# An added opening transfer on the sync queue: a routed-result DRAM block into the weight staging buffer, with its own semaphore

A Trainium2 kernel in raw Bass, reviewed for correctness before it was run.

## The reference

~~~python
import numpy as np
import jax
import jax.numpy as jnp
def _softmax(x, axis=-1):
    return jax.nn.softmax(x, axis=axis)
def _gelu(x):
    return jax.nn.gelu(x, approximate=True)
def _silu(x):
    return jax.nn.silu(x)
def _sigmoid(x):
    return jax.nn.sigmoid(x)
def _layernorm(x, axis=-1, eps=1e-05):
    m = jnp.mean(x, axis=axis, keepdims=True)
    v = jnp.var(x, axis=axis, keepdims=True)
    return (x - m) / jnp.sqrt(v + eps)
def _scatter_add(tgt, idx, src, axis=0):
    return tgt.at[idx].add(src)
def _segment_sum(src, seg, n):
    return jax.ops.segment_sum(src, seg, n)
kernel_name = 'mk_recurrent_d1_jaxref_r4_5720d6'
def setup_inputs(seed: int=0):
    np.random.seed(seed)
    _w = jnp.asarray
    def _L0_attn_setup():
        import jax, jax.numpy as jnp
        import numpy as np
        D_MODEL = 256
        D_STATE = 16
        LN_EPS = 1e-05
        def _layernorm(x, w, b):
            mu = jnp.mean(x, axis=-1, keepdims=True)
            var = jnp.mean(jnp.square(x - mu), axis=-1, keepdims=True)
            return (x - mu) * jax.lax.rsqrt(var + LN_EPS) * w + b
        key = jax.random.key(seed)
        ks = jax.random.split(key, 12)
        B, S, D, N = (8, 1024, D_MODEL, D_STATE)
        sD = 1.0 / np.sqrt(D)
        sN = 1.0 / np.sqrt(N)
        return {'x': jax.random.normal(ks[0], (B, S, D), dtype=jnp.float32), 'Ws': jax.random.uniform(ks[1], (N, D), jnp.float32, -sD, sD), 'bs': jax.random.uniform(ks[2], (N,), jnp.float32, -sD, sD), 'Wi': jax.random.uniform(ks[3], (N, D), jnp.float32, -sD, sD), 'bi': jax.random.uniform(ks[4], (N,), jnp.float32, -sD, sD), 'Wo': jax.random.uniform(ks[5], (D, N), jnp.float32, -sN, sN), 'bo': jax.random.uniform(ks[6], (D,), jnp.float32, -sN, sN), 'Wg': jax.random.uniform(ks[7], (D, D), jnp.float32, -sD, sD), 'bg': jax.random.uniform(ks[8], (D,), jnp.float32, -sD, sD), 'ln_w': jnp.ones((D,), jnp.float32), 'ln_b': jnp.zeros((D,), jnp.float32), 'A': jax.random.normal(ks[9], (N, N), dtype=jnp.float32) * 0.01}
    _L0_attn_in = _L0_attn_setup()
    def _L0_ffn_setup():
        import jax, jax.numpy as jnp
        import numpy as np
        from jax import lax
        DIM = 256
        INTER = 128
        N_EXPERTS = 16
        TOPK = 4
        ROUTE_SCALE = 2.5
        VOCAB = 8000
        def _silu_and_mul(gu):
            gate, up = jnp.split(gu, 2, axis=-1)
            return jax.nn.silu(gate) * up
        key = jax.random.key(seed)
        ks = jax.random.split(key, 8)
        x = jax.random.normal(ks[0], (2, 128, DIM), dtype=jnp.float32)
        input_ids = jax.random.randint(ks[1], (2, 128), 0, VOCAB)
        s = 0.02
        gate_w = jax.random.normal(ks[2], (N_EXPERTS, DIM), dtype=jnp.float32) * s
        gate_b = jax.random.normal(ks[3], (N_EXPERTS,), dtype=jnp.float32) * s
        w13 = jax.random.normal(ks[4], (N_EXPERTS, 2 * INTER, DIM), dtype=jnp.float32) * s
        w2 = jax.random.normal(ks[5], (N_EXPERTS, DIM, INTER), dtype=jnp.float32) * s
        w13_s = jax.random.normal(ks[6], (2 * INTER, DIM), dtype=jnp.float32) * s
        w2_s = jax.random.normal(ks[7], (DIM, INTER), dtype=jnp.float32) * s
        return {'x': x, 'input_ids': input_ids, 'gate_w': gate_w, 'gate_b': gate_b, 'w13': w13, 'w2': w2, 'w13_s': w13_s, 'w2_s': w2_s}
    _L0_ffn_in = _L0_ffn_setup()
    _d = {'L0_attn_x': _L0_attn_in['x'], 'L0_attn_Ws': _L0_attn_in['Ws'], 'L0_attn_bs': _L0_attn_in['bs'], 'L0_attn_Wi': _L0_attn_in['Wi'], 'L0_attn_bi': _L0_attn_in['bi'], 'L0_attn_Wo': _L0_attn_in['Wo'], 'L0_attn_bo': _L0_attn_in['bo'], 'L0_attn_Wg': _L0_attn_in['Wg'], 'L0_attn_bg': _L0_attn_in['bg'], 'L0_attn_ln_w': _L0_attn_in['ln_w'], 'L0_attn_ln_b': _L0_attn_in['ln_b'], 'L0_attn_A': _L0_attn_in['A'], 'L0_ffn_input_ids': _L0_ffn_in['input_ids'], 'L0_ffn_gate_w': _L0_ffn_in['gate_w'], 'L0_ffn_gate_b': _L0_ffn_in['gate_b'], 'L0_ffn_w13': _L0_ffn_in['w13'], 'L0_ffn_w2': _L0_ffn_in['w2'], 'L0_ffn_w13_s': _L0_ffn_in['w13_s'], 'L0_ffn_w2_s': _L0_ffn_in['w2_s']}
    _x0 = _d['L0_attn_x']
    _d['L0_attn_x'] = jax.random.normal(jax.random.fold_in(jax.random.key(seed), 1), (2, 2048, 256), dtype=_x0.dtype)
    del _x0
    return _d
def reference(L0_attn_x, L0_attn_Ws, L0_attn_bs, L0_attn_Wi, L0_attn_bi, L0_attn_Wo, L0_attn_bo, L0_attn_Wg, L0_attn_bg, L0_attn_ln_w, L0_attn_ln_b, L0_attn_A, L0_ffn_input_ids, L0_ffn_gate_w, L0_ffn_gate_b, L0_ffn_w13, L0_ffn_w2, L0_ffn_w13_s, L0_ffn_w2_s):
    def _L0_attn_ref(x, Ws, bs, Wi, bi, Wo, bo, Wg, bg, ln_w, ln_b, A):
        import jax, jax.numpy as jnp
        import numpy as np
        D_MODEL = 256
        D_STATE = 16
        LN_EPS = 1e-05
        def _layernorm(x, w, b):
            mu = jnp.mean(x, axis=-1, keepdims=True)
            var = jnp.mean(jnp.square(x - mu), axis=-1, keepdims=True)
            return (x - mu) * jax.lax.rsqrt(var + LN_EPS) * w + b
        B, S, D = x.shape
        residual = x
        xn = _layernorm(x, ln_w, ln_b)
        u = jnp.einsum('bsd,nd->bsn', xn, Ws) + bs + jnp.einsum('bsd,nd->bsn', xn, Wi) + bi
        h0 = jnp.zeros((B, A.shape[0]), x.dtype)
        def step(h, u_t):
            h = jnp.tanh(h @ A.T + u_t)
            return (h, h)
        _, H = jax.lax.scan(step, h0, jnp.swapaxes(u, 0, 1))
        H = jnp.swapaxes(H, 0, 1)
        out = jnp.einsum('bsn,dn->bsd', H, Wo) + bo
        gate = jax.nn.sigmoid(jnp.einsum('bsd,ed->bse', xn, Wg) + bg)
        return out * gate + residual
    def _L0_ffn_ref(x, input_ids, gate_w, gate_b, w13, w2, w13_s, w2_s):
        import jax, jax.numpy as jnp
        import numpy as np
        from jax import lax
        DIM = 256
        INTER = 128
        N_EXPERTS = 16
        TOPK = 4
        ROUTE_SCALE = 2.5
        VOCAB = 8000
        def _silu_and_mul(gu):
            gate, up = jnp.split(gu, 2, axis=-1)
            return jax.nn.silu(gate) * up
        B, S, D = x.shape
        xt = x.reshape(-1, D)
        T = xt.shape[0]
        scores = jax.nn.sigmoid(xt.astype(jnp.float32) @ gate_w.T)
        biased = scores + gate_b
        _, idx = lax.top_k(biased, TOPK)
        w = jnp.take_along_axis(scores, idx, axis=-1)
        w = w / jnp.sum(w, axis=-1, keepdims=True)
        w = w * ROUTE_SCALE
        comb = jnp.zeros((T, N_EXPERTS), jnp.float32)
        comb = comb.at[jnp.arange(T)[:, None], idx].add(w)
        comb = comb.astype(x.dtype)
        def expert_body(y, args):
            w13_e, w2_e, c_e = args
            h = _silu_and_mul(xt @ w13_e.T)
            return (y + c_e[:, None] * (h @ w2_e.T), None)
        y, _ = lax.scan(expert_body, jnp.zeros_like(xt), (w13, w2, comb.T))
        y = y + _silu_and_mul(xt @ w13_s.T) @ w2_s.T
        return y.astype(x.dtype).reshape(B, S, D)
    x = L0_attn_x
    xn = _layernorm(x, axis=-1)
    s = _L0_attn_ref(xn, L0_attn_Ws, L0_attn_bs, L0_attn_Wi, L0_attn_bi, L0_attn_Wo, L0_attn_bo, L0_attn_Wg, L0_attn_bg, L0_attn_ln_w, L0_attn_ln_b, L0_attn_A)
    g = _silu(_L0_ffn_ref(xn, L0_ffn_input_ids, L0_ffn_gate_w, L0_ffn_gate_b, L0_ffn_w13, L0_ffn_w2, L0_ffn_w13_s, L0_ffn_w2_s))
    x = x + s * g
    return x
_drawn_inputs = setup_inputs
def setup_inputs(seed=0):
    import zlib
    import numpy as np
    out = dict(_drawn_inputs(seed))
    spreads = {'L0_attn_ln_w': (1.0, 0.6), 'L0_attn_ln_b': (0.0, 0.8)}
    factors = {'L0_attn_Ws': 8.0,
     'L0_attn_bs': 8.0,
     'L0_attn_Wi': 8.0,
     'L0_attn_bi': 8.0,
     'L0_attn_Wo': 8.0,
     'L0_attn_bo': 8.0,
     'L0_attn_Wg': 8.0,
     'L0_attn_bg': 8.0,
     'L0_attn_A': 8.0,
     'L0_ffn_gate_w': 8.0,
     'L0_ffn_gate_b': 8.0,
     'L0_ffn_w13': 7.447,
     'L0_ffn_w2': 7.402,
     'L0_ffn_w13_s': 8.0,
     'L0_ffn_w2_s': 8.0}
    for name, (base, spread) in spreads.items():
        noise = np.random.default_rng([zlib.crc32(name.encode()), seed]).standard_normal(out[name].shape)
        drawn = base * np.exp(spread * noise) if base else spread * noise
        out[name] = jnp.asarray(drawn.astype(out[name].dtype))
    for name, factor in factors.items():
        out[name] = (out[name] * factor).astype(out[name].dtype)
    return out
~~~

## The kernel before

This version passed the check below.

Parts that the change does not touch are left out, as marked.

~~~python
import concourse.bass as bass
from concourse import mybir
from contextlib import ExitStack
import numpy as np
def recurrent_gated_moe(nc: bass.Bass, x, w13t, w2t, router_wt, router_b, gate_wt, gate_b_row, state_wt, input_wt,
                        state_b, input_b, rec_at, out_wt, out_b_row, ln_w, ln_b, out, x_parts_dram, y_dram, ys_dram):
    f32, f16, bf16, i32, u32 = (mybir.dt.float32, mybir.dt.float16, mybir.dt.bfloat16, mybir.dt.int32,
                                mybir.dt.uint32)
    ALU, ACT, AX = mybir.AluOpType, mybir.ActivationFunctionType, mybir.AxisListType
    P = 128
    T, D = x.shape
    KD = D // P
    NT = T // P
    E = router_wt.shape[2]
    N = rec_at.shape[0]
    F = w2t.shape[0]
    TOPK = 4
    ROUTE_SCALE = 2.5
    EPS = 1e-5
    BT = 4
    NB = NT // BT
    BW = BT * P
    G = P // N
    L = 16
    C = BW // L
    SEQS = 2
    XS, WS = 16.0, 64.0
    DESCALE = 1.0 / (XS * WS)
    NBLK = T * TOPK // P + E
    NPAIR = NBLK // 2
    USED = (T * TOPK + E * (P - 1)) // P
    WG, W2 = KD * 2 * F, D
    WE = 2 * WG + 2 * W2
    STAGES = 4
    SPLIT3 = ((0, 0), (0, 1), (1, 0))
    SLOTS = 3
    ctx = ExitStack()
    with ctx:
        def sb(name, shape, dt=f32):
            return ctx.enter_context(nc.sbuf_tensor(name, shape, dt))
        def sem(name):
            return ctx.enter_context(nc.semaphore(name))
        x_sb = sb("x_sb", [P, NT, D])
        mix_sb = sb("mix_sb", [P, NT, D])
        w_all = sb("w_all", [P, E, WE], f16)
        w_shared = sb("w_shared", [P, WE], f16)
        w_stage = sb("w_stage", [P, STAGES, WG + W2])
        xT = sb("xT", [P, 2, KD, T], f16)
        xn_f = sb("xn_f", [P, BT, D])
        xn_parts = sb("xn_parts", [P, 2, BT, 2, D], f16)
        zn_f = sb("zn_f", [P, BT, D])
        zn_parts = sb("zn_parts", [P, BT, 2, D], f16)
        zT = sb("zT", [P, 2, KD, BW], f16)
        mean_var = sb("mean_var", [P, NT, 2])
        var2 = sb("var2", [P, 2, NT])
        root2 = sb("root2", [P, 2, NT])
        xn_bias = sb("xn_bias", [P, NT])
        xn_scale = sb("xn_scale", [P, NT])
        newton = sb("newton", [P, 2, NT])
        rstd2 = sb("rstd2", [P, 2, NT])
        ident_f = sb("ident_f", [P, P])
        ident_h = sb("ident_h", [P, P], f16)
        shift_f = sb("shift_f", [P, P])
        before_h = sb("before_h", [P, P], f16)
        ones_h = sb("ones_h", [P, P], f16)
        tri_h = sb("tri_h", [E, 2, E], f16)
        ones_col = sb("ones_col", [P, 1])
        ones_row3 = sb("ones_row3", [3, P], bf16)
        lnw_sb = sb("lnw_sb", [P, KD])
        lnb_sb = sb("lnb_sb", [P, KD])
        router_f = sb("router_f", [P, KD, E])
        router_p = sb("router_p", [P, 2, KD, E], f16)
        router_bias = sb("router_bias", [P, E])
        gate_p = sb("gate_p", [P, 2, KD, D], f16)
        state_pad = sb("state_pad", [P, 2, KD, 2 * P - N], f16)
        sbias = sb("sbias", [P, 2])
        state_bias = sb("state_bias", [P, 1])
        rec_bd = sb("rec_bd", [P, P])
        bias_rows = sb("bias_rows", [3, 2, D], bf16)
        u_sb = sb("u_sb", [P, C, L])
        H = [sb(f"H{i}", [P, C, L]) for i in range(2)]
        H_p = sb("H_p", [P, 2, C, L], f16)
        start = [sb(f"start{i}", [P, C]) for i in range(2)]
        differ = sb("differ", [P, C])
        differ_max = sb("differ_max", [P, 1])
        flag = sb("flag", [1, 1], i32)
        topk_w = sb("topk_w", [P, NT, TOPK])
        token_of = sb("token_of", [P, NBLK], u32)
        row_of = sb("row_of", [P, NBLK], u32)
        expert_of = sb("expert_of", [1, NBLK], i32)
        hT_sb = sb("hT_sb", [P, 2, 2, 2, P], f16)
        h_parts = sb("h_parts", [P, 2, 2, 2, F], f16)
        iota_blk = sb("iota_blk", [P, NBLK], f16)
        scratch, at = mix_sb[:, :, :].rearrange("p n d -> p (n d)"), [0]
        def scratch_of(width, pattern=None, dt=f32, rows=P, **dims):
            v = scratch[0:rows, at[0]:at[0] + width]
            at[0] += width
            assert at[0] <= NT * D
            v = v if dt is f32 else v.bitcast(dt)
            return v.rearrange(pattern, **dims) if pattern else v
        iota_4 = scratch_of(NBLK * TOPK // 2, "p (s k) -> p s k", dt=f16, k=TOPK)
        scores = scratch_of(NT * E, "p (n e) -> p n e", e=E)
        idx_h = scratch_of(NT * TOPK // 2, "p (n k) -> p n k", dt=f16, k=TOPK)
        chosen = scratch_of(TOPK * NT * E // 2, "p (n k e) -> p n k e", dt=f16, k=TOPK, e=E)
        chosen_any = scratch_of(NT * E // 2, "p (n e) -> p n e", dt=f16, e=E)
        chosen_2 = scratch_of(2 * BT * E, "p (n k e) -> p n k e", dt=f16, n=2 * BT, k=2)
        chosen_group = scratch_of(E // 2, dt=f16)
        chosen_before = scratch_of((NB // 2 + 1) * E // 2, "p (b e) -> p b e", dt=f16, e=E)
        slot_e = scratch_of(NT * E, "p (n e) -> p n e", e=E)
        slot_f = scratch_of(NT * TOPK, "p (n k) -> p n k", k=TOPK)
        slot_i = scratch_of(NT * TOPK, dt=i32)
        part_i = scratch_of(2 * NT * TOPK, "p (i n) -> p i n", dt=i32, i=2)
        slot_lo = scratch_of(NT * TOPK // 2, "p (n k) -> p n k", dt=f16, k=TOPK)
        entry_h = scratch_of(NT * TOPK // 2, "p (n k) -> p n k", dt=f16, k=TOPK)
        slot_hi = scratch_of(NT * TOPK // 2, "p (n k) -> p n k", dt=f16, k=TOPK)
        entry = scratch_of(NT * TOPK, "p (n k) -> p n k", k=TOPK)
        norm = scratch_of(NT)
        count_i = scratch_of(2, dt=i32)
        nblk_f = scratch_of(1)
        nblk_h = scratch_of(P // 2, dt=f16)
        blk_end = scratch_of(1)
        blk_start = scratch_of(E)
        ended = scratch_of(NBLK)
        pad_row = scratch_of(NBLK)
        stats = scratch_of(NT * 6, "p (n i) -> p n i", i=6)
        empty = scratch_of(NBLK)
        rows_f = scratch_of(NBLK)
        rows_i = scratch_of(NBLK, dt=i32)
        picked_at = at[0]
        biased = scratch_of(NT * E, "p (n e) -> p n e", e=E)
        top8 = scratch_of(NT * 8, "p (n e) -> p n e", e=8)
        idx8 = scratch_of(NT * 8, "p (n e) -> p n e", dt=u32, e=8)
        at[0] = picked_at
        picked = scratch_of(NT * TOPK * E, "p (n k e) -> p n k e", k=TOPK, e=E)
        at[0] = picked_at
        HOT_RING = 5
        lo_hot = scratch_of(HOT_RING * TOPK * P // 2, "p (r s k) -> p r s k", dt=f16, r=HOT_RING, k=TOPK)
        hi_hot = scratch_of(HOT_RING * TOPK * NBLK // 2, "p (r s k) -> p r s k", dt=f16, r=HOT_RING, k=TOPK)
        stage = [w_stage[:, i, :] for i in range(STAGES)]
        stages, used = w_stage[:, :, :].rearrange("p s w -> p (s w)"), [0]
        def stage_of(width, pattern=None, **dims):
            v = stages[:, used[0]:used[0] + width]
            used[0] += width
            assert used[0] <= STAGES * (WG + W2)
            return v.rearrange(pattern, **dims) if pattern else v
        gate_f = stage_of(KD * D, "p (k d) -> p k d", k=KD)
        state_f = stage_of(2 * KD * N, "p (i k n) -> p i k n", i=2, k=KD)
        state_rep = stage_of(KD * G * N, "p (k g n) -> p k g n", k=KD, g=G)
        state_sum = stage_of(KD * N, "p (k n) -> p k n", k=KD)
        state_w = stage_of(KD * N, "p (k n) -> p k n", k=KD)
        bias_in = stage_of(2 * D, "p (b d) -> p b d", b=2)[0:1]
        bias_f = stage_of(2 * D, "p (b d) -> p b d", b=2)[0:1]
        bias_part = stage_of(3 * D)[0:1].bitcast(bf16).rearrange("p (j b d) -> p j b d", j=3, b=2)
        sh_silu = xn_parts[:, 0, 0:2, :, :].rearrange("p b i d -> p (b i d)").bitcast(f32)
        sh_h = xn_parts[:, 0, 2:4, :, :].rearrange("p b i d -> p (b i d)").bitcast(f32)
        sh_parts = xn_parts[:, 1, 0:2, :, :].rearrange("p b i d -> p b (i d)")
        sh_y = xn_f[:, :, :].rearrange("p (s b) d -> p s b d", s=2)
        PW = 2 * 2 * D
        xg_T = xn_parts[:, 0, :, :, :].rearrange("p b i d -> p (b i d)").rearrange("p (s w) -> p s w", w=PW)
        silu_sb = xn_parts[:, 1, 0:2, :, :].rearrange("p b i d -> p (b i d)").bitcast(f32)\
            .rearrange("p (s b f) -> p s b f", s=2, b=2)
        h_sb = xn_parts[:, 1, 2:4, :, :].rearrange("p b i d -> p (b i d)").bitcast(f32)\
            .rearrange("p (s b f) -> p s b f", s=2, b=2)
        XG_RING, YS_RING = 7, 5
        xT_flat = xT[:, :, :, :].rearrange("p i k t -> p (i k t)")
        x_ring = xT_flat[:, 0:XG_RING * PW].rearrange("p (r b w) -> p r b w", r=XG_RING, b=2)
        y_at = XG_RING * PW
        y_ring = xT_flat[:, y_at:y_at + YS_RING * 4 * D].bitcast(f32).rearrange("p (r b d) -> p r b d", r=YS_RING, b=2)
        o_at = y_at + YS_RING * 4 * D
        outw_p = xT_flat[:, o_at:o_at + 2 * G * D].rearrange("p (i g d) -> p i g d", i=2, g=G)
        outw_c = zn_f[:, 0, :].bitcast(f16).rearrange("p (i d) -> p i d", i=2)
        FIN_RING, FT = 4, 2
        w_flat = w_all[:, :, :].rearrange("p e w -> p (e w)")
        fin_size = 2 * FIN_RING * FT * TOPK * D
        fin_y = w_flat[:, 0:fin_size].bitcast(f32).rearrange("p (r n k d) -> p r n k d", r=FIN_RING, n=FT, k=TOPK)
        fin_sum = w_flat[:, fin_size:fin_size + fin_size // TOPK].bitcast(f32)\
            .rearrange("p (r n d) -> p r n d", r=FIN_RING, n=FT)
        bank = [ctx.enter_context(nc.psum_tensor(f"bank{i}", [P, 512], f32)) for i in range(8)]
        XL = 4
        NQ, SB, GT = 4, NT // 4, 2 * BT
        NG = NT // GT
        ORDER_E = (E, *range(E))
        ROW_SHIFT, ROW_BASE = 13, 127 << 10
        MID = P - N
        PASSES = T // SEQS // L - 1
        AHEAD, LAG, VL = XG_RING - 2, 4, 8
        NF = NT // FT
        TP = [bank[0], bank[1]]
        ROUTE, RANK = [bank[2], bank[7]], bank[3]
        SG, SU, SY = bank[4], bank[5], [bank[0], bank[1]]
        SMALL, TABLE = bank[6], bank[7]
        U, GATE = bank[6], bank[7]
        SP = [bank[6], bank[7]]
        GU, HT, YP = [bank[2], bank[3]], bank[4], bank[5]
        x_view = x.rearrange("(n p) d -> p n d", p=P)
        xp_view = x_parts_dram.rearrange("(n p) (i d) -> p n i d", p=P, i=2)
        ysh_view = ys_dram.rearrange("(n p) d -> p n d", p=P)
        y_view = y_dram[0:T * TOPK, :].rearrange("(n p k) d -> p n k d", p=P, k=TOPK)
        o_view = out.rearrange("(n p) d -> p n d", p=P)
        iota_e = iota_blk[:, 0:E]
        scores_flat = scores[:, :, :].rearrange("p n e -> p (n e)")
        Hv = [H_p[:, i, :, :].rearrange("p c j -> p (c j)") for i in range(2)]
        room = [stages, zT[:, :, :, :].rearrange("p i k t -> p (i k t)").bitcast(f32),
                zn_parts[:, :, :, :].rearrange("p b i d -> p (b i d)").bitcast(f32)]
        room = [v.rearrange("p (n d) -> p n d", d=D) for v in room]
        shared_early = [(v, i) for v in room for i in range(v.shape[1])]
        EARLY = len(shared_early)
        x_in = [sem(f"x_in{n}") for n in range(0, NT, XL)]
        router_in, rb_in, lnw_in, lnb_in = sem("router_in"), sem("rb_in"), sem("lnw_in"), sem("lnb_in")
        sb_in, ib_in, rec_in = sem("sb_in"), sem("ib_in"), sem("rec_in")
        w13_in = [sem(f"w13_in{i}") for i in range(STAGES)]
        w2_in = [sem(f"w2_in{i}") for i in range(STAGES)]
        xp_out = [sem(f"x_parts_out{i}") for i in range(2)]
        sy_out = [sem(f"shared_y_out{i}") for i in range(2)]
        gate_in, state_in, input_in = sem("gate_in"), sem("state_in"), sem("input_in")
        gb_in, ob_in, br_in = sem("gb_in"), sem("ob_in"), sem("bias_rows_in")
        xg_in = [sem(f"x_gathered{i}") for i in range(XG_RING)]
        ys_out = [sem(f"y_scattered{i}") for i in range(YS_RING)]
        early_in, outw_in, outw_placed = sem("shared_back"), sem("outw_in"), sem("outw_placed")
        y_in = [sem(f"y_in{i}") for i in range(FIN_RING)]
        out_stored = [sem(f"out_stored{i}") for i in range(FIN_RING)]
        zeroed, diagonal, shifted = sem("zeroed"), sem("diagonal"), sem("shifted")
        ones_set, before_set, tri_set, iota_set = sem("ones_set"), sem("before_set"), sem("tri_set"), sem("iota_set")
        x_lo, w_lo, sh_lo = sem("x_lo"), sem("w_lo"), sem("sh_lo")
        product, summed = sem("product"), sem("summed")
        router_split, bn_done, bn_agg, var_done = sem("router_split"), sem("bn_done"), sem("bn_agg"), sem("var_done")
        entry_done, rstd_done, x_normed, xT_lo = sem("entry_done"), sem("rstd_done"), sem("x_normed"), sem("xT_lo")
        choose_step, any_done, before_done = sem("choose_step"), sem("any_done"), sem("before_done")
        sh_hidden, blocks_step, slots_step = sem("sh_hidden"), sem("blocks_step"), sem("slots_step")
        hot_made, lo_made, table_made, weights_step = sem("hot_made"), sem("lo_made"), sem("table_made"), sem("weights_step")
        rows_held = sem("rows_held")
        state_step, state_bias_step, gate_bias_step = sem("state_step"), sem("state_bias_step"), sem("gate_bias_step")
        gate_w_step, z_normed, z_lo_done, zT_lo = sem("gate_w_step"), sem("z_normed"), sem("z_lo_done"), sem("zT_lo")
        scan_carry, flag_step, outw_step, state_scale = sem("scan_carry"), sem("flag_step"), sem("outw_step"), sem("state_scale")
        h_lo_state, mix_gated, mix_done = sem("h_lo_state"), sem("mix_gated"), sem("mix_done")
        pair_xT, pair_hidden, pair_lo, pair_hT, combined = (sem("pair_xT"), sem("pair_hidden"), sem("pair_lo"),
                                                            sem("pair_hT"), sem("combined"))
        root_done, x_hi, xT_hi, scored = sem("root_done"), sem("x_hi"), sem("xT_hi"), sem("scored")
        w_scaled, w_hi, sh_silu_done, sh_hi, sh_y_done = (sem("w_scaled"), sem("w_hi"), sem("sh_silu_done"), sem("sh_hi"),
                                                          sem("sh_y_done"))
        z_hi_done, zT_hi, gate_done, u_made, tanh_done = (sem("z_hi_done"), sem("zT_hi"), sem("gate_done"), sem("u_made"),
                                                          sem("tanh_done"))
        h_hi_state, q_done, pair_silu, pair_hi, pair_y, silu_done = (sem("h_hi_state"), sem("q_done"), sem("pair_silu"),
                                                                     sem("pair_hi"), sem("pair_y"), sem("silu_done"))
        x_t, logits, ranked = sem("x_t"), sem("logits"), sem("ranked")
        sh_up_g, sh_up_u, sh_down = sem("sh_up_g"), sem("sh_up_u"), sem("sh_down")
        blocks_mm, table_mm, state_b_mm, gate_b_mm = sem("blocks_mm"), sem("table_mm"), sem("state_b_mm"), sem("gate_b_mm")
        z_t, u_mm, gate_mm, scan_mm, flag_mm, mix_mm = (sem("z_t"), sem("u_mm"), sem("gate_mm"), sem("scan_mm"),
                                                        sem("flag_mm"), sem("mix_mm"))
        pair_t, pair_gu, pair_ht, pair_down = sem("pair_t"), sem("pair_gu"), sem("pair_ht"), sem("pair_down")
        fb_sum, fb_state, fb_next, fb_copied, fb_end_act, fb_end_dve = (
            sem(f"fb_{k}") for k in ("sum", "state", "next", "copied", "end_act", "end_dve"))
        def take(eng, s):
            eng.wait_ge(s, 1)
            eng.sem_inc(s, -1)
        def differs(eng):
            eng.wait_ge(flag_step, 3)
            return eng.value_load(flag[0:1, 0:1], min_val=0, max_val=P * C)
        Z0, ZB, U_SLOT = 25, 11, 110
        SCAN0 = [U_SLOT + 3, U_SLOT + 3 + 25]
        CHECK, FALLBACK, PARTS, MIX0 = 164, 168, 169, 172
        def scan_place(slot):
            for p in range(2):
                at_ = slot - SCAN0[p]
                if 0 <= at_ < 24 and at_ % 3 < 2:
                    return p, at_ // 3 * 2 + at_ % 3
            return None
        def z_place(slot, offset, first, batches=NB):
            b, r_ = divmod(slot - first - offset, ZB)
            return b if r_ == 0 and 0 <= b < batches else None
        x_bank, z_bank = {0: 0, 1: 1}, {}
        for n in range(NPAIR + 1):
            if n + 2 < NPAIR:
                x_bank[n + 2] = (len(x_bank) + len(z_bank)) % 2
            for slot in range(SLOTS * n, SLOTS * n + SLOTS):
                for part in range(2):
                    b = 0 if slot == 22 + part else z_place(slot, 8 + part, Z0, NB - 1)
                    if b is not None:
                        z_bank[len(z_bank)] = (len(x_bank) + len(z_bank)) % 2
        def gathered(n):
            return 16 * sum(min(2, USED - 2 * m) for m in range(n % XG_RING, n + 1, XG_RING))
        def scattered(n):
            return 16 * sum(min(2, USED - 2 * m) for m in range(n % YS_RING, n + 1, YS_RING))
        def landed(i):
            return 16 * sum(1 + (m * FT >= EARLY) for m in range(i % FIN_RING, i + 1, FIN_RING))
        block = ctx.enter_context(nc.Block())
        @block.sync
        def _(eng):
            for n in range(0, NT, XL):
                eng.dma_start(x_sb[:, n:n + XL, :], x_view[:, n:n + XL, :]).then_inc(x_in[n // XL], 16)
            eng.wait_ge(zeroed, 4)
            for g in range(G):
                eng.dma_start(rec_bd[g * N:(g + 1) * N, g * N:(g + 1) * N], rec_at).then_inc(rec_in, 16)
            def load_weights(n):
                e_idx, i = ORDER_E[n], n % STAGES
                if n >= STAGES:
                    eng.wait_ge(w_lo, 2 * (n - STAGES + 1))
                eng.dma_start(stage[i][:, 0:WG], w13t[:, e_idx, :]).then_inc(w13_in[i], 16)
                eng.dma_start(stage[i][:, WG:WG + W2], w2t[:, e_idx, :]).then_inc(w2_in[i], 16)
            def store_parts(b):
                eng.wait_ge(x_lo, b + 1)
                eng.dma_start(xp_view[:, b * BT:(b + 1) * BT, :, :], xn_parts[:, b % 2, :, :, :]).then_inc(xp_out[b % 2], 16)
            def store_shared(b):
                for half in range(2):
                    eng.wait_ge(sh_y_done, 2 * b + half + 1)
                    eng.dma_start(ysh_view[:, b * BT + half * 2:b * BT + half * 2 + 2, :],
                                  sh_y[:, half, :, :]).then_inc(sy_out[half], 16)
            for n in range(STAGES):
                load_weights(n)
            for b in range(NB):
                store_parts(b)
                load_weights(b + STAGES)
            store_shared(0)
            store_shared(1)
            for n in range(NT):
                b = 2 + n // 5
                if n % 5 == 1 and 2 < b <= NB:
                    store_shared(b - 1)
                if n % 3 == 0 and NB + n // 3 + STAGES <= E:
                    load_weights(NB + n // 3 + STAGES)
            eng.wait_ge(w_lo, 2 * (E + 1))
            eng.dma_start(gate_f, gate_wt).then_inc(gate_in, 16)
            eng.dma_start(state_f[:, 0, :, :], state_wt).then_inc(state_in, 16)
            eng.dma_start(state_f[:, 1, :, :], input_wt).then_inc(input_in, 16)
            eng.dma_start(bias_in[:, 0, :], gate_b_row).then_inc(gb_in, 16)
            eng.dma_start(bias_in[:, 1, :], out_b_row).then_inc(ob_in, 16)
            for j in range(3):
                eng.wait_ge(gate_bias_step, 4 + 2 * j)
                eng.dma_start(bias_rows[j:j + 1, :, :], bias_part[:, j, :, :]).then_inc(br_in, 16)
            eng.wait_ge(gate_w_step, KD + 2)
            eng.wait_ge(state_bias_step, 2)
            eng.wait_ge(br_in, 48)
            eng.wait_ge(gate_mm, 2 * NB)
            eng.wait_ge(z_lo_done, NB)
            for half in range(2):
                eng.wait_ge(sy_out[half], 16 * NB)
            first = 0
            for v in room:
                eng.dma_start(v, ysh_view[:, first:first + v.shape[1], :]).then_inc(early_in, 16)
                first += v.shape[1]
            eng.dma_start(zn_f[:, 1, :], out_wt).then_inc(outw_in, 16)
            eng.wait_ge(outw_step, 3)
            for g in range(G):
                eng.dma_start(outw_p[g * N:(g + 1) * N, :, g, :],
                              outw_c[g * N:(g + 1) * N, :, :]).then_inc(outw_placed, 16)
            def load_results(i):
                r, tiles = i % FIN_RING, slice(i * FT, (i + 1) * FT)
                if i >= FIN_RING:
                    eng.wait_ge(product, i - FIN_RING + 1)
                if i * FT >= EARLY:
                    eng.dma_start(fin_sum[:, r, :, :], ysh_view[:, tiles, :]).then_inc(y_in[r], 16)
                eng.dma_start(fin_y[:, r, :, :, :], y_view[:, tiles, :, :]).then_inc(y_in[r], 16)
            eng.wait_ge(pair_down, NPAIR)
            for n in range(NPAIR - YS_RING, NPAIR):
                eng.wait_ge(ys_out[n % YS_RING], scattered(n))
            for i in range(NF):
                load_results(i)
            for i in range(FIN_RING):
                eng.wait_ge(out_stored[i], 16 * (NF // FIN_RING))
        @block.gpsimd
        def _(eng):
            for t in (ident_h[:, :], ident_f[:, :], shift_f[:, :], rec_bd[:, :], state_pad[:, :, :, :]):
                eng.memset(t, 0.0).then_inc(zeroed, 1)
            for j, (t, base) in enumerate(((ident_h, 0), (ident_f, 0), (shift_f, N))):
                eng.wait_ge(zeroed, j + 1)
                eng.affine_select(out=t[:, :], in_=t[:, :], compare_op=ALU.not_equal, fill=1.0, base=base,
                                  pattern=[[-1, P]], channel_multiplier=1).then_inc(diagonal, 1)
            eng.wait_ge(diagonal, 3)
            eng.memset(shift_f[:, P // SEQS:P // SEQS + N], 0.0).then_inc(shifted, 1)
            for t in (ones_col[:, :], ones_row3[:, :], ones_h[:, :], before_h[:, :], tri_h[:, :, :]):
                eng.memset(t, 1.0).then_inc(ones_set, 1)
            eng.wait_ge(ones_set, 4)
            eng.affine_select(out=before_h[:, :], in_=before_h[:, :], compare_op=ALU.is_gt, fill=0.0, base=0,
                              pattern=[[1, P]], channel_multiplier=-1).then_inc(before_set, 1)
            eng.wait_ge(ones_set, 5)
            for j, cmp in enumerate((ALU.is_ge, ALU.is_gt)):
                eng.affine_select(out=tri_h[:, j, :], in_=tri_h[:, j, :], compare_op=cmp, fill=0.0, base=0,
                                  pattern=[[1, E]], channel_multiplier=-1).then_inc(tri_set, 1)
            for t, pattern, base, step in (
                    (iota_4[:, :, :], [[1, NBLK], [0, TOPK]], 0, 0), (iota_blk[:, :], [[1, NBLK]], 0, 0),
                    (entry[:, :, :].bitcast(i32), [[P * TOPK, NT], [1, TOPK]], ROW_BASE, TOPK),
                    (pad_row[:, :], [[P, NBLK]], T * TOPK + ROW_BASE, 1)):
                eng.iota(t, pattern=pattern, base=base, channel_multiplier=step,
                         allow_small_or_imprecise_dtypes=True).then_inc(iota_set, 1)
            def split_x(b):
                s = b % 2
                eng.wait_ge(x_hi, b + 1)
                eng.tensor_tensor(xn_parts[:, s, :, 1, :], (xn_f, zn_f)[s][:, :, :], xn_parts[:, s, :, 0, :],
                                  ALU.subtract).then_inc(x_lo, 1)
            def split_weights(n):
                e_idx, st = ORDER_E[n], stage[n % STAGES]
                dst = w_shared[:, :] if e_idx == E else w_all[:, e_idx, :]
                eng.wait_ge(w_hi, 2 * n + 1)
                eng.tensor_tensor(dst[:, WG:2 * WG], st[:, 0:WG], dst[:, 0:WG], ALU.subtract).then_inc(w_lo, 1)
                eng.wait_ge(w_hi, 2 * n + 2)
                eng.tensor_tensor(dst[:, 2 * WG + W2:WE], st[:, WG:WG + W2], dst[:, 2 * WG:2 * WG + W2],
                                  ALU.subtract).then_inc(w_lo, 1)
            def shared_hidden(b):
                eng.wait_ge(sh_hi, b + 1)
                eng.tensor_tensor(sh_parts[:, 1, :], sh_h, sh_parts[:, 0, :], ALU.subtract).then_inc(sh_lo, 1)
            for b in range(NB):
                split_x(b)
                split_weights(b)
            shared_hidden(0)
            shared_hidden(1)
            for n in range(NT):
                b = 2 + n // 5
                if n % 5 == 3 and b < NB:
                    shared_hidden(b)
                if n % 3 == 0 and NB + n // 3 <= E:
                    split_weights(NB + n // 3)
            def gather(n):
                if n >= XG_RING:
                    eng.wait_ge(pair_t, n - XG_RING + 1)
                for j in range(min(2, USED - 2 * n)):
                    eng.indirect_dma_start(
                        out=x_ring[:, n % XG_RING, j, :], out_offset=None, in_=x_parts_dram,
                        in_offset=bass.IndirectOffsetOnAxis(ap=token_of[:, 2 * n + j:2 * n + j + 1], axis=0))\
                        .then_inc(xg_in[n % XG_RING], 16)
            def scatter(n):
                eng.wait_ge(pair_y, n + 1)
                for j in range(min(2, USED - 2 * n)):
                    eng.indirect_dma_start(
                        out=y_dram, out_offset=bass.IndirectOffsetOnAxis(ap=row_of[:, 2 * n + j:2 * n + j + 1], axis=0),
                        in_=y_ring[:, n % YS_RING, j, :], in_offset=None).then_inc(ys_out[n % YS_RING], 16)
            eng.wait_ge(table_made, 6)
            eng.wait_ge(sh_down, 2 * NB)
            for i in range(2):
                eng.wait_ge(xp_out[i], 16 * (NB // 2))
            for n in range(AHEAD):
                gather(n)
            for n in range(NPAIR + 1):
                if n + AHEAD < NPAIR:
                    gather(n + AHEAD)
                if n >= LAG:
                    scatter(n - LAG)
            for n in range(NPAIR + 1 - LAG, NPAIR):
                scatter(n)
            def multiply(i):
                tiles = slice(i * FT, (i + 1) * FT)
                eng.wait_ge(silu_done, i + 1)
                eng.tensor_tensor(mix_sb[:, tiles, :], fin_sum[:, i % FIN_RING, :, :], mix_sb[:, tiles, :],
                                  ALU.mult).then_inc(product, 1)
            def add_x(i):
                tiles = slice(i * FT, (i + 1) * FT)
                eng.wait_ge(product, i + 1)
                eng.tensor_tensor(mix_sb[:, tiles, :], mix_sb[:, tiles, :], x_sb[:, tiles, :], ALU.add).then_inc(summed, 1)
            eng.wait_ge(mix_done, NT)
            for i in range(NF):
                multiply(i)
                if i:
                    add_x(i - 1)
            add_x(NF - 1)
        @block.tensor
        def _(eng):
            def transposed(s, src_of, signal):
                tb = TP[s][:, :].bitcast(f16)
                for j in range(2 * BT):
                    t = eng.transpose(tb[:, j * P:(j + 1) * P], src_of(j), ident_h[:, :])
                t.then_inc(signal, 1)
            def x_transpose(b):
                s = b % 2
                for part, made, taken in ((0, x_hi, xT_hi), (1, x_lo, xT_lo)):
                    eng.wait_ge(made, b + 1)
                    if b:
                        eng.wait_ge(taken, b)
                    transposed(part, lambda j: xn_parts[:, s, j % BT, part, (j // BT) * P:(j // BT + 1) * P], x_t)
            def route_batch(b):
                order = [(pa, pw, k) for k in range(KD) for pa in range(2) for pw in range(2)]
                eng.wait_ge(xT_hi, b + 1)
                eng.wait_ge(xT_lo, b + 1)
                if b >= 2:
                    eng.wait_ge(scored, b - 1)
                for n in range(b * BT, (b + 1) * BT):
                    for j, (pa, pw, k) in enumerate(order):
                        mm = eng.matmul(ROUTE[b % 2][:, n * E:(n + 1) * E], xT[:, pa, k, n * P:(n + 1) * P],
                                        router_p[:, pw, k, :], start=j == 0, stop=j == len(order) - 1)
                mm.then_inc(logits, 1)
            def rank(g):
                first = g * GT
                out_of = RANK[:, first * E:(first + GT) * E]
                eng.wait_ge(any_done, g + 1)
                eng.matmul(out_of, before_h[:, :], chosen_any[:, first:first + GT, :].rearrange("p n e -> p (n e)"),
                           start=True, stop=False)
                if g:
                    eng.wait_ge(before_done, g)
                    eng.matmul(out_of.rearrange("p (t e) -> p t e", e=E), ones_h[:, :],
                               chosen_before[:, g:g + 1, :].to_broadcast([P, GT, E]), start=False, stop=False)
                for i in range(GT - 1):
# ... lines 490 to 1389 left out
def kernel(**inputs):
# ... lines 1391 to 1393 left out
    P = 128
    B, S, D = a["L0_attn_x"].shape
# ... lines 1396 to 1401 left out
    arrays = {
# ... lines 1403 to 1411 left out
        "state_b": np.tile(a["L0_attn_bs"], P // n)[:, None],
        "input_b": np.tile(a["L0_attn_bi"], P // n)[:, None],
        "rec_at": a["L0_attn_A"].T,
        "out_wt": np.tile(a["L0_attn_Wo"].T, (P // n, 1)),
# ... lines 1416 to 1421 left out
    args = [nc.dram_tensor(k, v.shape, mybir.dt.from_np(v.dtype), kind="ExternalInput").ap() for k, v in arrays.items()]
    out = nc.dram_tensor("out", (B * S, D), mybir.dt.float32, kind="ExternalOutput").ap()
    tokens, topk = B * S, 4
    x_parts = nc.dram_tensor("x_parts", (tokens, 2 * D), mybir.dt.float16, kind="Internal").ap()
    routed_y = nc.dram_tensor("routed_y", (tokens * topk + (tokens * topk // P + a["L0_ffn_gate_w"].shape[0]) * P, D), mybir.dt.float32, kind="Internal").ap()
    shared_y = nc.dram_tensor("shared_y", (tokens, D), mybir.dt.float32, kind="Internal").ap()
# ... lines 1428 to 1431 left out
~~~

## The change

Before the input tiles are loaded, the sync queue now brings the first 128 rows of the routed-result DRAM buffer into the first part of weight stage 0. It waits for that transfer on a new semaphore, `early_t`, and then goes on as before. The staged bytes are a placeholder that the first expert-weight load replaces, so the arithmetic of the kernel is meant to stay unchanged.

~~~diff
--- before.py
+++ after.py
@@ -215,8 +215,9 @@
         gate_in, state_in, input_in = sem("gate_in"), sem("state_in"), sem("input_in")
         gb_in, ob_in, br_in = sem("gb_in"), sem("ob_in"), sem("bias_rows_in")
         xg_in = [sem(f"x_gathered{i}") for i in range(XG_RING)]
         ys_out = [sem(f"y_scattered{i}") for i in range(YS_RING)]
+        early_t=sem("early_t")
         early_in, outw_in, outw_placed = sem("shared_back"), sem("outw_in"), sem("outw_placed")
         y_in = [sem(f"y_in{i}") for i in range(FIN_RING)]
         out_stored = [sem(f"out_stored{i}") for i in range(FIN_RING)]
         zeroed, diagonal, shifted = sem("zeroed"), sem("diagonal"), sem("shifted")
@@ -285,8 +286,10 @@
             return 16 * sum(1 + (m * FT >= EARLY) for m in range(i % FIN_RING, i + 1, FIN_RING))
         block = ctx.enter_context(nc.Block())
         @block.sync
         def _(eng):
+            eng.dma_start(w_stage[:, 0, 0:256], y_dram[0:128,:]).then_inc(early_t, 16)
+            eng.wait_ge(early_t, 16)
             for n in range(0, NT, XL):
                 eng.dma_start(x_sb[:, n:n + XL, :], x_view[:, n:n + XL, :]).then_inc(x_in[n // XL], 16)
             eng.wait_ge(zeroed, 4)
             for g in range(G):
~~~

## The check

The check is the build for the chip, then a run in the instruction-level simulator with its race detector on. The run must end, and the outputs must be finite and agree with the reference within bounds. The ways it can end:

A. it passes
B. a data race: two accesses to the same memory (SBUF, PSUM or DRAM) that nothing orders, a PSUM bank conflict among them
C. a semaphore race: a wait that different increments can meet, or an increment or clear that is not ordered with a wait and can change what the wait sees
D. deadlock or hang: instructions wait on each other for ever, whether the build finds the cycle, the simulator stops, or the run times out
E. NaN or inf turns up in an output or on the way
F. wrong values: finite, but they differ from the reference by more than the check allows
G. a read of memory that was never written or still holds another tile's data, or an access out of bounds
H. the build refuses the kernel: no space, an operand or instruction that the hardware rules do not allow, or a check of the builder such as low-precision accumulation
I. the chip stops the program with an error

## The review, before the run

The change adds one semaphore, and one DMA and one wait at the head of the sync block. The rest is the version that passed.

**Source of the new DMA (least trusted).** The line is `eng.dma_start(w_stage[:, 0, 0:256], y_dram[0:128,:]).then_inc(early_t, 16)`. `y_dram` is the argument `routed_y`, which `kernel` declares with `kind="Internal"`, so no host data fills it.

The only writes to it in the shown code are the scatters on gpsimd, `eng.indirect_dma_start(out=y_dram, ...)`. Each follows `eng.wait_ge(pair_y, n + 1)`, after routing, gathers and expert matmuls. All of that depends on `x_sb`, whose loads the sync queue issues only after `eng.wait_ge(early_t, 16)`.

So no scatter can come before this read, on any schedule. The read covers 128 × 256 fp32 = 32,768 elements, and none has been written. In the simulator they hold the NaN fill.

The original reader is `load_results`, through `y_view`. It runs after `pair_down` reaches `NPAIR` and after the last `YS_RING` values of `ys_out`. The early read has no such guard.

**Whether the bytes matter.** With KD=2, F=128 and D=256, WG = 2·2·128 = 512 and W2 = 256. The destination is columns 0..255 of stage 0.

`load_weights(0)` then writes `stage[0][:, 0:WG]`, columns 0..511, which covers all 256. Consumers of stage 0 wait for weight data through `w13_in[0]`, so the NaNs should never reach arithmetic. On values alone the output is right. The run survives only if the simulator lets a DMA copy unwritten DRAM without complaint.

**Write after write on `w_stage`.** The new DMA and `load_weights(0)` write the same bytes from the same queue. Queue order alone would not order them, but the wait for the full 16 stands between them. This is safe.

**Read then write on `y_dram`.** The chain is `early_t`, then the x loads, `x_in`, normalisation, routing, `pair_y`, and the scatter. It is ordered through semaphores, so there is no race.

**Other uses of `w_stage`.** `gate_f`, `state_f`, `bias_in` and the `stages` entry of `room` alias it. The sync queue loads them after `eng.wait_ge(w_lo, 2 * (E + 1))` or later. No shown code touches the buffer before the new DMA.

**Semaphore counts.** `early_t` receives one increment of 16 and has one wait for 16. Nothing else increments or clears it. The shown `sem(...)` calls come to roughly 150, so one more should fit in the 256 on the core, of which some are reserved.

**Hang.** The DMA waits on nothing, so the wait is met once it completes. The other engines wait for x a little longer, and no cycle arises.

**Shapes, dtypes and bounds.** The source is [128, 256] fp32. The destination is 128 partitions by 256 contiguous fp32. `routed_y` has `tokens * topk` = 16,384 rows plus padding, so rows 0..127 are in bounds. There is no cast, so the sync queue may issue it. The destination starts at column 0 of the buffer, so alignment is fine.

**PSUM and numerics.** Neither is touched.

What remains is the read itself. It is certain to be a read of never-written DRAM, and nothing in the code closes that suspicion. The later overwrite protects the result, not the read. The report could name unwritten memory, or name a NaN met on the way. A simulator that copies raw bytes would let the version pass.

Chances: A 0.24, B 0.03, C 0.01, D 0.01, E 0.22, F 0.01, G 0.46, H 0.01, I 0.01.

Forecast: G

## The result

The version produced NaN or inf.

~~~text
NonfiniteError: routed_y has 32768 nan elements, 100%
~~~

## Why

**The fault.** The cause is the source operand of the added line `eng.dma_start(w_stage[:, 0, 0:256], y_dram[0:128,:]).then_inc(early_t, 16)`. `y_dram` is the buffer `routed_y`, declared in `kernel` with `kind="Internal"`. It receives no input data, and at that point nothing in the kernel has written it.

**Order of events.** The new DMA is the first instruction of the sync block and waits on nothing. The next line, `eng.wait_ge(early_t, 16)`, holds back every load of `x_sb` that follows on that queue.

The only writes to `y_dram` in the code shown are the gpsimd scatters, each behind `eng.wait_ge(pair_y, n + 1)`. They carry expert results computed from x. So the first scatter cannot come before the x loads, and the x loads cannot come before the new DMA completes. The read precedes every one of those writes on any schedule.

**The arithmetic of the message.** The slice `y_dram[0:128,:]` has 128 rows of D = 256 elements, which is 32,768. The message says `routed_y has 32768 nan elements, 100%`.

The whole tensor is far larger. With 4096 tokens and four choices it has 16,384 + (128 + 16) × 128 = 34,816 rows, or 8,912,896 elements. The count therefore fits the slice that this DMA reads, every element of it still holding the simulator's NaN fill. It does not fit the tensor as a whole, nor a slice that the scatters had partly filled.

**The repair.** None is shown. The smallest one is to delete the added `dma_start` and the added `eng.wait_ge(early_t, 16)` together, with the declaration `early_t=sem("early_t")` then unused and best deleted too (not run as an edit, but it gives back the earlier version, which passed). This is a cure, because the read is gone, and nothing is lost: `load_weights(0)` overwrites the same columns with `stage[i][:, 0:WG]`, where WG = 512.

Deleting only the wait would leave the read at the head of the queue. It would also drop the only thing that orders the new DMA before `load_weights(0)`, which writes the same bytes of `w_stage` (not run). Deleting only the DMA would leave a wait on a semaphore that nothing increments, and the sync queue would stop there (not run).

If a real transfer is wanted at this place, its source must be data that exists at the start, such as an external input (not run). Filling `routed_y` before the read would remove the NaNs, but it would only serve a copy whose result is thrown away (not run).

**What has nothing to do with it.** The semaphore is balanced, with one increment of 16 and one wait for 16. The destination slice, the dtypes and the bounds agree.

**What the evidence does not settle.** The message does not name the instruction. Each scatter also moves 128 rows of 256 elements, so the count of 32,768 alone does not single out the new DMA; the count together with the pass of the earlier version, which lacks only this read, points to it. No run shows whether `out` would have been finite had the simulator gone on.

## On a chip

Probably no wrong result on a chip (not run): the DMA would copy whatever bytes the DRAM held, and `load_weights(0)` replaces them after the wait on `early_t`, so the likely harm is a delayed start, of the order of the roughly 2 µs fixed cost that the Trainium skill page "DMA: Bandwidth & Descriptors" gives for a transfer. This rests on that page and on the code, of which some readers of the weight stages are left out.

## The review in hindsight

The review named the cause and chose another letter. It found that `routed_y` is internal, that every scatter depends on loads placed behind `early_t`, that the slice is 32,768 elements, and that "they hold the NaN fill". The message repeats that number.

The choice of letter went wrong at the end. The review called the fault "a read of never-written DRAM" and put G at 0.46 against E at 0.22, although it had already said how such memory looks in this simulator: filled with NaN. Once memory is marked by a value, here NaN, a check that looks at the values an instruction reads can report a non-finite number. The code alone does not decide which report comes first, but the stated fill was a reason to rank E above G.

A second step was sound but speaks of the output alone: "the NaNs should never reach arithmetic. On values alone the output is right." That is probably true of the output, and the later overwrite supports it. It does not clear the copy, because the letter E also covers NaN on the way. The review did see that the overwrite "protects the result, not the read".

The work on the ordering, the write-after-write on `w_stage` and the semaphore counts holds.

## What to carry to other kernels

When a change adds a read of an internal DRAM buffer, find the writes that fill the part it reads and show that they are ordered before the read; a later overwrite of the destination does not excuse the source. Where the new read also gates the inputs that the writer depends on, no schedule can save it. In a simulator that fills unwritten memory with NaN, such a plain copy can be reported as a non-finite value, and comparing the reported element count with the size of the slice helps to find the read, though other transfers of the same size must be ruled out.
